# GNN kernel: synchronisation of the tensor engine's chunk loop where it goes from counted chunks to uncounted ones

A Trainium2 kernel in raw Bass, reviewed for correctness before it was run.

## The reference

~~~python
import numpy as np
import jax
import jax.numpy as jnp
def _softmax(x, axis=-1):
    return jax.nn.softmax(x, axis=axis)
def _gelu(x):
    return jax.nn.gelu(x, approximate=True)
def _silu(x):
    return jax.nn.silu(x)
def _sigmoid(x):
    return jax.nn.sigmoid(x)
def _layernorm(x, axis=-1, eps=1e-05):
    m = jnp.mean(x, axis=axis, keepdims=True)
    v = jnp.var(x, axis=axis, keepdims=True)
    return (x - m) / jnp.sqrt(v + eps)
def _scatter_add(tgt, idx, src, axis=0):
    return tgt.at[idx].add(src)
def _segment_sum(src, seg, n):
    return jax.ops.segment_sum(src, seg, n)
kernel_name = 'mk_gnn_preln_d2_gnn_r8_b52c8a'
def setup_inputs(seed: int=0):
    np.random.seed(seed)
    _w = jnp.asarray
    def _rec_inputs():
        import jax
        import jax.numpy as jnp
        _gk = jax.random.key(seed)
        x = -0.0003713 + 1 * jax.random.normal(jax.random.fold_in(_gk, 1), (6250, 128), jnp.float32)
        _s = jax.random.randint(jax.random.fold_in(_gk, 2), (50000,), 0, 6250, jnp.int32)
        _d = jax.random.randint(jax.random.fold_in(_gk, 3), (50000,), 0, 6250, jnp.int32)
        _loop = jnp.arange(6250, dtype=jnp.int32)
        src = jnp.concatenate([_s, _d, _loop])
        dst = jnp.concatenate([_d, _s, _loop])
        _o = jnp.argsort(dst, stable=True)
        src = src[_o]
        dst = dst[_o]
        edge_attr_128 = -4.0964e-05 + 1.00013 * jax.random.normal(jax.random.fold_in(_gk, 11), (106250, 128), jnp.float32)
        edge_weight = jax.random.uniform(jax.random.fold_in(_gk, 13), (106250,), jnp.float32, 0.0, 0.999999)
        return (x, src, dst, edge_attr_128, edge_weight)
    x, src, dst, edge_attr_128, edge_weight = _rec_inputs()
    def _L0_gnn_setup():
        import jax, jax.numpy as jnp
        import numpy as np
        N, E = (12500, 80000)
        D_IN, D_EDGE, D_OUT = (128, 128, 128)
        key = jax.random.key(seed)
        ks = jax.random.split(key, 7)
        x = jax.random.normal(ks[0], (N, D_IN), jnp.float32)
        src = jax.random.randint(ks[1], (E,), 0, N, dtype=jnp.int32)
        dst = jax.random.randint(ks[2], (E,), 0, N, dtype=jnp.int32)
        edge_index = jnp.stack([src, dst], axis=0)
        edge_weight = jax.random.uniform(ks[3], (E,), jnp.float32)
        edge_attr = jax.random.normal(ks[4], (E, D_EDGE), jnp.float32)
        W_msg = jax.random.normal(ks[5], (2 * D_IN + D_EDGE, D_OUT), jnp.float32) / jnp.sqrt(2.0 * D_IN + D_EDGE)
        W_self = jax.random.normal(ks[6], (D_IN, D_OUT), jnp.float32) / jnp.sqrt(float(D_IN))
        return {'x': x, 'edge_index': edge_index, 'edge_weight': edge_weight, 'edge_attr': edge_attr, 'W_msg': W_msg, 'W_self': W_self}
    _L0_gnn_all = _L0_gnn_setup()
    _L0_gnn_in = {k: v for k, v in _L0_gnn_all.items() if k in ('W_msg', 'W_self')}
    del _L0_gnn_all
    def _L1_gnn_setup():
        import jax, jax.numpy as jnp
        import numpy as np
        N = 6250
        E = 200000
        D_IN = 128
        D_HID = 128
        def _sage_conv(x, src, dst, W_l, b_l, W_r, num_nodes):
            msgs = x[src]
            agg = jax.ops.segment_sum(msgs, dst, num_segments=num_nodes)
            cnt = jax.ops.segment_sum(jnp.ones((src.shape[0],), x.dtype), dst, num_segments=num_nodes)
            mean = agg / jnp.maximum(cnt, 1.0)[:, None]
            return mean @ W_l.T + b_l + x @ W_r.T
        key = jax.random.key(seed)
        k_x, k_e, k1, k2, k3, k4 = jax.random.split(key, 6)
        x = jax.random.normal(k_x, (N, D_IN), dtype=jnp.float32)
        edge_index = jax.random.randint(k_e, (2, E), 0, N, dtype=jnp.int32)
        s1 = 1.0 / np.sqrt(D_IN)
        s2 = 1.0 / np.sqrt(D_HID)
        W1_l = jax.random.uniform(k1, (D_HID, D_IN), jnp.float32, -s1, s1)
        b1_l = jnp.zeros((D_HID,), jnp.float32)
        W1_r = jax.random.uniform(k2, (D_HID, D_IN), jnp.float32, -s1, s1)
        W2_l = jax.random.uniform(k3, (D_HID, D_HID), jnp.float32, -s2, s2)
        b2_l = jnp.zeros((D_HID,), jnp.float32)
        W2_r = jax.random.uniform(k4, (D_HID, D_HID), jnp.float32, -s2, s2)
        return {'x': x, 'edge_index': edge_index, 'W1_l': W1_l, 'b1_l': b1_l, 'W1_r': W1_r, 'W2_l': W2_l, 'b2_l': b2_l, 'W2_r': W2_r}
    _L1_gnn_all = _L1_gnn_setup()
    _L1_gnn_in = {k: v for k, v in _L1_gnn_all.items() if k in ('W1_l', 'b1_l', 'W1_r', 'W2_l', 'b2_l', 'W2_r')}
    del _L1_gnn_all
    return {'x': x, 'src': src, 'dst': dst, 'edge_attr_128': edge_attr_128, 'edge_weight': edge_weight, 'L0_gnn_W_msg': _L0_gnn_in['W_msg'], 'L0_gnn_W_self': _L0_gnn_in['W_self'], 'L1_gnn_W1_l': _L1_gnn_in['W1_l'], 'L1_gnn_b1_l': _L1_gnn_in['b1_l'], 'L1_gnn_W1_r': _L1_gnn_in['W1_r'], 'L1_gnn_W2_l': _L1_gnn_in['W2_l'], 'L1_gnn_b2_l': _L1_gnn_in['b2_l'], 'L1_gnn_W2_r': _L1_gnn_in['W2_r']}
def reference(x, src, dst, edge_attr_128, edge_weight, L0_gnn_W_msg, L0_gnn_W_self, L1_gnn_W1_l, L1_gnn_b1_l, L1_gnn_W1_r, L1_gnn_W2_l, L1_gnn_b2_l, L1_gnn_W2_r):
    import jax
    import jax.numpy as jnp
    def _L0_gnn_ref(x, edge_index, edge_weight, edge_attr, W_msg, W_self):
        import jax, jax.numpy as jnp
        import numpy as np
        N, E = (12500, 80000)
        D_IN, D_EDGE, D_OUT = (128, 128, 128)
        src, dst = (edge_index[0], edge_index[1])
        d = x.shape[1]
        W_i, W_j, W_e = (W_msg[:d], W_msg[d:2 * d], W_msg[2 * d:])
        h_i = x @ W_i
        h_j = x @ W_j
        msg = h_i[dst] + h_j[src] + edge_attr @ W_e
        msg = edge_weight[:, None] * msg
        agg = jax.ops.segment_sum(msg, dst, num_segments=x.shape[0])
        return agg + x @ W_self
    def _L1_gnn_ref(x, edge_index, W1_l, b1_l, W1_r, W2_l, b2_l, W2_r):
        import jax, jax.numpy as jnp
        import numpy as np
        N = 6250
        E = 200000
        D_IN = 128
        D_HID = 128
        def _sage_conv(x, src, dst, W_l, b_l, W_r, num_nodes):
            msgs = x[src]
            agg = jax.ops.segment_sum(msgs, dst, num_segments=num_nodes)
            cnt = jax.ops.segment_sum(jnp.ones((src.shape[0],), x.dtype), dst, num_segments=num_nodes)
            mean = agg / jnp.maximum(cnt, 1.0)[:, None]
            return mean @ W_l.T + b_l + x @ W_r.T
        src, dst = (edge_index[0], edge_index[1])
        num_nodes = x.shape[0]
        h = _sage_conv(x, src, dst, W1_l, b1_l, W1_r, num_nodes)
        h = jax.nn.relu(h)
        h = _sage_conv(h, src, dst, W2_l, b2_l, W2_r, num_nodes)
        return jax.nn.log_softmax(h, axis=-1)
    edge_index = jnp.stack([src, dst])
    h = jnp.maximum(_layernorm(x, axis=-1), 0.0)
    x = x + _L0_gnn_ref(h, edge_index, edge_weight, edge_attr_128, L0_gnn_W_msg, L0_gnn_W_self)
    h = jnp.maximum(_layernorm(x, axis=-1), 0.0)
    x = x + _L1_gnn_ref(h, edge_index, L1_gnn_W1_l, L1_gnn_b1_l, L1_gnn_W1_r, L1_gnn_W2_l, L1_gnn_b2_l, L1_gnn_W2_r)
    return x
_drawn_inputs = setup_inputs
def setup_inputs(seed=0):
    import zlib
    import numpy as np
    out = dict(_drawn_inputs(seed))
    spreads = {'L1_gnn_b1_l': (0.0, 0.8), 'L1_gnn_b2_l': (0.0, 0.613)}
    factors = {'L1_gnn_W1_l': 2.858, 'L1_gnn_W2_l': 2.669}
    for name, (base, spread) in spreads.items():
        noise = np.random.default_rng([zlib.crc32(name.encode()), seed]).standard_normal(out[name].shape)
        drawn = base * np.exp(spread * noise) if base else spread * noise
        out[name] = jnp.asarray(drawn.astype(out[name].dtype))
    for name, factor in factors.items():
        out[name] = (out[name] * factor).astype(out[name].dtype)
    return out
~~~

## The kernel before

This version failed with a data race:

~~~text
PsumBankConflict: PSUM bank conflict (core 0): PE WRITE(psW1) and the earlier Activation READ(psW1) both use PSUM bank 7, partitions 0-31, and nothing orders them: the earlier instruction is Activation instruction #1388 and engine PE is only synchronized with Activation instructions through #1382. Two engines may not access one 2048-byte PSUM bank within the same 32-partition quadrant at the same time, reads included and whether or not their bytes overlap (here partitions 0-127 on Activation and 0-0 on PE): the bank is one single-ported RAM per partition and the hardware does not arbitrate. On trn2 the NEFF runs to completion and NRT reports TRAINIUM_NC_ERROR_TYPE_PSUM_COLLISION (NRT_EXEC_COMPLETED_WITH_ERR, code 1004), a colliding read can return corrupted data and a colliding Activation or DVE write is mostly dropped; measured for every pairing of a PE write, an Activation read or write and a DVE read or write in one block, clean across quadrants and across banks. Order the two with a semaphore wait, or put them on different banks. (neuron-cc's scheduler fences such pairs, in a pass concourse does not run; Tile serializes the accesses to each PSUM bank.)
Prior Instruction I-3610 : ACT Activation out=[dt.float16@region_set+57604:[[60266, 128], [50, 49], [1, 10]]] in=[dt.float32@psW1_set+512:[[1024, 128], [1, 49], [49, 10]], 0, 1, 0] func=ActivationFunctionType.Copy  update:S[staged_n]++1
[cut]
~~~

Parts that the change does not touch are left out, as marked.

~~~python
from contextlib import ExitStack
import concourse.bass as bass
from concourse import mybir
P = 128
NODES, EDGES, FEATS = 6250, 106250, 128
BLOCKS = -(-NODES // P)
USED = BLOCKS * P
TILES = 13
CHUNK = P * TILES
CHUNKS = -(-EDGES // CHUNK)
LINE = CHUNKS * TILES
ACC = (BLOCKS + 1) * P
PAD_NODE = ACC - 1
EPS = 1e-5
UNROLL = 7
STEPS = BLOCKS // UNROLL
PARTS = ((0, 4), (4, 3))
KEYS = BLOCKS
GROUP = 5
GCOLS = GROUP * KEYS
GROUPS = 20
NCHUNK = GROUPS * GROUP
BANKS = GROUPS // 2
BCOLS = 2 * GCOLS
HALF = GROUPS // 2
HNODES = HALF * GROUP
COUNTED = 50
HALVES = 2 * COUNTED
SUPER = 7
SNODES = SUPER * HNODES
SUPERS = 14
UNIT = 125
UNITS = 11
DENSE = NODES - UNITS * UNIT
UTILES = 18
UEDGES = UTILES * P
UHALF = UTILES // 2
UGROUPS = UNIT // GROUP
SEGMENTS = ((0, 2), (2, 4), (4, 6), (6, 7))
MIX_AT = {3: 0, 6: 1, 8: 2, 11: 3, 13: 4}
TURN_AT = {4: 0, 7: 1, 9: 2, 12: 3}
UNIT_AT = {2: 0, 3: 1, 4: 2, 6: 3, 7: 4, 8: 5, 9: 6, 11: 7, 12: 8, 13: 9}
POINTS = CHUNKS * GROUPS // P
RECORD = 4
SP_GROUPS = 8
EDGE_WORDS = TILES * FEATS + 2 * TILES
BATCHES = (((0, 4), (4, 7), (7, 10)), ((0, 3), (3, 7), (7, 10)))
NODES_AT = (2, 0)
LATE = STEPS - 2
# ... lines 50 to 54 left out
def gnn_program(nc, x, src, dst, dst_lines, factor_lines, edges, weights, biases, out):
    f32, i32, f16 = mybir.dt.float32, mybir.dt.int32, mybir.dt.float16
    ALU = mybir.AluOpType
    ACT = mybir.ActivationFunctionType
    AX = mybir.AxisListType
    PADDED = CHUNKS * CHUNK
# ... lines 61 to 64 left out
    def scratch(name, shape, dt=f32):
        return nc.dram_tensor(name, shape, dt, kind="Internal").ap()
# ... lines 67 to 75 left out
    with ctx:
        def sb(name, shape, dt=f32):
            return ctx.enter_context(nc.sbuf_tensor(name, shape, dt))
        def ps(name, width=512):
            return ctx.enter_context(nc.psum_tensor(name, [P, width], f32))
        def sem(name):
            return ctx.enter_context(nc.semaphore(name))
# ... lines 83 to 87 left out
        ACCS, ROWS = 3 * ACC, TILES * FEATS
        GATHERED = ACCS + 3 * ROWS + 2 * EDGE_WORDS
        STAGED = KEYS * HNODES // 2
        RING = SUPER * KEYS * HNODES // 2
        POINTERS = CHUNKS * GROUPS
        REGION = max(GATHERED + 2 * STAGED, GATHERED + 2 * POINTERS + 1)
# ... lines 94 to 147 left out
        GW = GCOLS + 1 + P
        GHOTS = 2 * GROUPS
# ... lines 150 to 232 left out
        RUNS = ("main", "general")
# ... lines 234 to 259 left out
        deg_in, inv_made, inv_out = sem("deg_in"), sem("inv_made"), sem("inv_out")
        staged_n = sem("staged_n")
        counts_out = [sem(f"counts_out{h}") for h in range(2)]
        PASSES = (1, 2)
# ... lines 264 to 304 left out
        def main_pairs(engine, step):
            step(0, True, False, True)
            with engine.Fori(1, COUNTED // 2) as i:
                step(i, False, False, True)
            with engine.Fori(COUNTED // 2, CHUNKS // 2 - 1) as i:
                step(i, False, False, False)
            step(CHUNKS // 2 - 1, False, True, False)
        @block.sync
        def _(sp):
# ... lines 314 to 361 left out
            with sp.If(fast):
# ... lines 363 to 365 left out
                for h in range(2):
                    sp.wait_ge(counts_out[h], 16 * COUNTED)
                sp.dma_start(deg_lines, node_rows[1, :].rearrange("(p n) -> p n", p=P)).then_inc(deg_in, 16)
                _, firsts = nc.values_load_multi_w_load_instructions(
# ... lines 370 to 414 left out
            with sp.Else():
                for h in range(2):
                    sp.wait_ge(counts_out[h], 16 * COUNTED)
                for p in range(3):
                    if p == 0:
# ... lines 420 to 511 left out
                for acc in (accA, accE, accN):
                    pool.memset(acc, 0.0).then_inc(acc_zero[1], 1)
                gather(1, 0, (acc_zero[1], 3), table[0])
                for p in (1, 2):
                    pool.wait_ge(mixed[p - 1], BLOCKS)
                    pool.wait_ge(table_out[p], 16)
                    pool.wait_ge(h_turned[p], BLOCKS)
                    if p == 1:
                        pool.wait_ge(halves_lo[1], STEPS)
                    pool.memset(accA[:, :], 0.0).then_inc(acc_zero[1], 1)
                    if p == 1:
                        pool.memset(accN, 0.0).then_inc(acc_zero[1], 1)
                    gather(1, p, (table_out[p], 16), table[p])
        @block.scalar
        def _(act):
            act.wait_ge(consts, 16)
            def deviations(p, i):
                act.wait_ge(var_ready[p], i * UNROLL + UNROLL)
                at = bass.ds(i * UNROLL, UNROLL)
                nc.scalar.activation(std[:, at], meanvar[:, at, 1], ACT.Sqrt, bias=eps_col[:, 0:1]).then_inc(std_ready[p], 1)
            def normal_rows(p, i, to):
                act.wait_ge(norm_ready[p], i + 1)
                for k in range(UNROLL):
                    t = i * UNROLL + k
                    nc.scalar.activation(row(to, t), row(x_sb, t), ACT.Relu, bias=shift[:, bass.ds(t, 1)],
                                         scale=rstd[:, bass.ds(t, 1)]).then_inc(h_ready[p], 1)
            def high_half(p, i):
                at = bass.ds(i * UNROLL, UNROLL)
                act.wait_ge(h_ready[p], i * UNROLL + UNROLL)
                nc.scalar.activation(halves[:, at, 0, :], z_sb[:, at, :], ACT.Copy,
                                     scale=SCALE_1 if p == 1 else scaled[:, 0:1]).then_inc(halves_hi[p], 1)
            for s in range(STEPS + 1):
                if s < STEPS:
                    deviations(0, s)
                if s:
                    normal_rows(0, s - 1, h_sb)
            for t in range(1, POINTS, 2):
                act.wait_ge(lined, t + 1)
                if t > 1:
                    act.wait_ge(line_read[1], t // 2)
                nc.scalar.activation(junk[1], psL[t % 4][:, 0:LINE], ACT.Sign, bias=node_neg[:, t:t + 1], scale=-1.0,
                                     accum_out=in_line[:, t:t + 1])
                nc.scalar.activation(line_no[:, t:t + 1], psL[t % 4][:, LINE:LINE + 1], ACT.Copy).then_inc(line_read[1], 1)
            act.wait_ge(record_made, 4)
            act.wait_ge(parts_f, 4)
            act.wait_ge(unsorted_ready, 1)
            act.wait_ge(span_v, 2)
            with act.Fori(0, STEPS) as i:
                for q, (at, width) in enumerate(PARTS):
                    act.wait_ge(h_turned[0], i * UNROLL + (at + width))
                    nc.scalar.activation(hT[:, bass.ds((i * UNROLL + at) * P, width * P)],
                                         turn_bank[q][:, 0:width * P], ACT.Copy).then_inc(hT_ready[0], width)
            act.wait_ge(record_out, 32)
            act.wait_ge(below_ready, 2)
            load_records(act, 0, 0, SP_GROUPS, GROUPS)
            def keep_nodes(i, b, first, made):
                act.wait_ge(*made)
                if not first:
                    act.wait_ge(node_out[b], i * 16)
                nc.scalar.activation(node_sb[b], ps_nodes, ACT.Copy).then_inc(node_kept, 1)
                act.wait_ge(node_kept, i * 2 + (b + 1))
                act.dma_start(node_rows[:, bass.ds((i * 2 + b) * NCHUNK, NCHUNK)].rearrange("(a r) n -> a r n", a=1),
                              node_sb[b].rearrange("a (r n) -> a r n", r=2)).then_inc(node_out[b], 16)
            def step(i, first, last, dense):
                for b in range(2):
                    c = i * 2 + b
                    if not (last and b == 1):
                        if not (first and b == 0):
                            if dense:
                                act.wait_ge(ghot_ready, c * GHOTS)
                            else:
                                act.wait_ge(own_ready, c * 2)
                        load_records(act, 1 - b, c + 1, SP_GROUPS, GROUPS)
                    if not dense:
                        keep_nodes(i, b, False, (node_made, c - (COUNTED - 1)))
                        continue
                    for m, (lo, hi) in enumerate(BATCHES[b]):
                        act.wait_ge(counted, c * 3 + (m + 1))
                        for k in range(lo, hi):
                            h, at = k // (BANKS // 2), k % (BANKS // 2) * 2 * GROUP
                            if k % (BANKS // 2) == 0 and not (first and b == 0):
                                act.wait_ge(counts_out[h], c * 16)
                            nc.scalar.activation(staged[h][:, :, at:at + 2 * GROUP], psC[(b + m) % 2][k - lo][:, 0:BCOLS].rearrange("p (d a) -> p a d", a=KEYS),
                                                 ACT.Copy).then_inc(staged_n, 1)
                            if k % (BANKS // 2) == BANKS // 2 - 1:
                                act.wait_ge(staged_n, c * BANKS + (k + 1))
                                act.dma_start(counts[bass.ds(c * 2 + h, 1), :, :].rearrange("a p n -> p (a n)"),
                                              staged[h].rearrange("p a d -> p (a d)")).then_inc(counts_out[h], 16)
                        if m == NODES_AT[b]:
                            keep_nodes(i, b, first, (counted, c * 3 + (m + 1)))
            main_pairs(act, step)
            deviations(1, 0)
            with act.Fori(1, STEPS) as i:
                deviations(1, i)
                normal_rows(1, i - 1, z_sb)
                high_half(1, i - 1)
            normal_rows(1, STEPS - 1, z_sb)
            high_half(1, STEPS - 1)
            fast = act.value_load(fast_row[0:1, 0:1], min_val=0, max_val=1)
            with act.Fori(0, STEPS) as i:
                for at, width in PARTS:
                    t = i * UNROLL + at
                    act.wait_ge(mix_read[1], t + width)
                    z = z_sb[:, bass.ds(t, width), :]
                    nc.scalar.activation(z, z, ACT.Relu).then_inc(h_ready[2], width)
            with act.If(fast):
                act.wait_ge(top_v, 6 + len(SEGMENTS))
                with act.Fori(0, STEPS) as i:
                    high_half(2, i)
            for n, (lo, hi) in enumerate(SEGMENTS):
                act.wait_ge(soft_max, n + 1)
                with act.Fori(lo, hi) as i:
                    for k in range(UNROLL):
                        t = i * UNROLL + k
                        nc.scalar.activation(hT[:, bass.ds(t * P, P)], row(z_sb, t), ACT.Exp,
                                             bias=shift[:, bass.ds(t, 1)], accum_out=rstd[:, bass.ds(t, 1)]).then_inc(soft_exp, 1)
                act.wait_ge(soft_exp, hi * UNROLL)
                nc.scalar.activation(std[:, lo * UNROLL:hi * UNROLL], rstd[:, lo * UNROLL:hi * UNROLL], ACT.Ln).then_inc(soft_ln, 1)
                if hi < STEPS:
                    nc.scalar.activation(table_mark[:, n:n + 1], eps_col[0:1, 0:1], ACT.Exp)
        @block.tensor
        def _(pe):
            pe.wait_ge(consts, 16)
            pe.wait_ge(span_v, 2)
            nc.tensor.transpose(psS[0:1, 0:P], line_min[:, :], ident[:, :]).then_inc(span_t, 1)
            nc.tensor.transpose(psS[0:1, P:2 * P], line_max[:, :], ident[:, :]).then_inc(span_t, 1)
            def turn(p, lo, hi):
                for s in range(lo, hi):
                    for q, (at, width) in enumerate(PARTS):
                        first = s * UNROLL + at
                        pe.wait_ge(h_ready[p], first + width)
                        if s:
                            pe.wait_ge(hT_ready[p], first + width - UNROLL)
                        for n in range(width):
                            last = nc.tensor.transpose(turn_bank[q][:, n * P:(n + 1) * P], (h_sb if p == 0 else z_sb)[:, first + n, :], ident[:, :])
                        last.then_inc(h_turned[p], width)
            TERMS = {0: ((accA, W_J), (accE, W_E), (accN, W_I)),
                     1: ((hT, W1_R), (accA, W1_L)), 2: ((hT, W2_R), (accA, W2_L))}
            def products(s, q, terms, bank):
                at, width = PARTS[q]
                for n in range(width):
                    columns = slice((s * UNROLL + at + n) * P, (s * UNROLL + at + n + 1) * P)
                    for k, (frm, w) in enumerate(terms):
                        last = nc.tensor.matmul(bank[:, n * FEATS:(n + 1) * FEATS], frm[:, columns], w_sb[:, w, :],
                                                start=(k == 0), stop=(k == len(terms) - 1))
                return last
            def mix(p, s):
                for q, (at, width) in enumerate(PARTS):
                    if s:
                        pe.wait_ge(mix_read[p], (s - 1) * UNROLL + at + width)
                    products(s, q, TERMS[p], psB[q]).then_inc(mixed[p], width)
            pe.wait_ge(parts_f, 4)
            pe.wait_ge(picks, 1)
            for t in range(POINTS):
                if t == 3:
                    pe.wait_ge(span_v, 4)
                    nc.tensor.matmul(psN[:, 0:CHUNKS], ones[0:1, :], base_f[0:1, :], start=True, stop=True).then_inc(span_t, 1)
                    pe.wait_ge(windows, 4)
                if t >= 4:
                    pe.wait_ge(line_read[t % 2], t // 2 - 1)
                for lo, hi in ((0, 512), (512, LINE + 1)):
                    for n in range(2):
                        last = nc.tensor.matmul(psL[t % 4][:, lo:hi], row_pick[:, t, :], dst_parts[n][:, lo:hi],
                                                start=(n == 0), stop=(n == 1))
                last.then_inc(lined, 1)
            pe.wait_ge(below_v, 1)
            for t in range(POINTS):
                nc.tensor.transpose(below_bank(t), below_f[:, t:t + 1], ident[:, :]).then_inc(below_t, 1)
            pe.wait_ge(unsorted_ready, 1)
            nc.tensor.transpose(psE[0:1, 0:P], unsorted[:, :], ident[:, :]).then_inc(test_t, 1)
            pe.wait_ge(below_ready, 2)
            turn(0, 0, STEPS)
            pe.wait_ge(hT_ready[0], BLOCKS)
            pe.wait_ge(const_in, 32)
            for s in range(STEPS):
                for q, (at, width) in enumerate(PARTS):
                    if s >= 2:
                        pe.wait_ge(own_read, (s - 2) * UNROLL + at + width)
                    for n in range(width):
                        t = s * UNROLL + at + n
                        last = nc.tensor.matmul(psB[s % 2 * 2 + q][:, n * FEATS:(n + 1) * FEATS], hT[:, t * P:(t + 1) * P], w_sb[:, W_SELF, :],
                                                start=True, stop=True)
                    last.then_inc(own_made, width)
            pe.wait_ge(own_read, BLOCKS)
            pe.wait_ge(fast_ready, 1)
            def sum_kind(n, lhs):
                for j in range(TILES):
                    last = nc.tensor.matmul(psA[:, n * P:(n + 1) * P], lhs(j), onehot[:, j, :], start=(j == 0), stop=(j == TILES - 1))
                return last
            def node_sums(c, first):
                pe.wait_ge(own_ready, c * 2 + 2)
                if not first:
                    pe.wait_ge(node_kept, c)
                nc.tensor.matmul(ps_nodes[:, 0:NCHUNK], ones[:, 0:1], own_weight, start=True, stop=True)
                return nc.tensor.matmul(ps_nodes[:, NCHUNK:2 * NCHUNK], ones_h[:, 0:1], own_hot,
                                        start=True, stop=True)
            def main_step(i, first, last, dense):
                for b in range(2):
                    c = i * 2 + b
                    if not dense:
                        node_sums(c, False).then_inc(node_made, 1)
                    pe.wait_ge(meta_in[0][b], (i + 1) * 16)
                    pe.wait_ge(hot_ready[0], c + 1)
                    sum_kind(1, lambda j: attr[b][:, j, :])
                    pe.wait_ge(rows_in[0][b], (i + 1) * (16 * TILES))
                    sum_kind(0, lambda j: rows[b][:, j, :]).then_inc(win_done[0], 1)
                    if not dense:
                        continue
                    for m, (lo, hi) in enumerate(BATCHES[b]):
                        banks = psC[(b + m) % 2]
                        free = (BATCHES[b][m - 2][1] if m >= 2 else BATCHES[1 - b][m + 1][1] - BANKS)
                        if not (first and b == 0 and m < 2):
                            pe.wait_ge(staged_n, c * BANKS + free)
                        if m == NODES_AT[b]:
                            node_sums(c, first and b == 0)
                        if b == 1 and m == 1:
                            pe.wait_ge(node_kept, c + 1)
                        for k in range(lo, hi):
                            if k % (BANKS // 2) == 0:
                                pe.wait_ge(ghot_ready, c * GHOTS + (k // (BANKS // 2) + 1) * (GHOTS // 2))
                            for h in range(2):
                                keys, residues = ghot(2 * k + h)
                                done = nc.tensor.matmul(banks[k - lo][:, h * GCOLS:(h + 1) * GCOLS], residues, keys, start=True, stop=True)
                        done.then_inc(counted, 1)
            main_pairs(pe, main_step)
            pe.wait_ge(staged_n, COUNTED * BANKS)
            pe.wait_ge(node_kept, CHUNKS)
            fast = pe.value_load(fast_row[0:1, 0:1], min_val=0, max_val=1)
            def mix_first():
                for s in range(STEPS + 2):
                    if s < STEPS:
                        pe.wait_ge(sums_ready[0], s + 1)
                        for q, (at, width) in enumerate(PARTS):
                            if s >= 2:
                                pe.wait_ge(mix_read[0], (s - 2) * UNROLL + at + width)
                            products(s, q, TERMS[0], psB[s % 2 * 2 + q]).then_inc(mixed[0], width)
                    if 2 <= s < LATE + 2:
                        turn(1, s - 2, s - 1)
                pe.wait_ge(mix_read[0], BLOCKS)
            def sum_super(p, k):
                r = k % 2
                pe.wait_ge(ring_in[p][r], (k // 2 + 1) * 16)
                pe.wait_ge(super_read[p], k + 1)
                tiles = ring[r].rearrange("p (c a d) -> p c a d", c=SUPER, a=KEYS)
                for a in range(BLOCKS):
                    if a % UNROLL == 0 and k == 0:
                        pe.wait_ge(halves_lo[p], a // UNROLL + 1)
                    for n in range(2):
                        last = nc.tensor.matmul((psA, psE)[r][:, 0:SNODES].rearrange("p (c d) -> p c d", c=SUPER), halves[:, a, n, :], tiles[:, :, a, :],
                                                start=(a == 0 and n == 0), stop=(a == BLOCKS - 1 and n == 1))
                last.then_inc(super_done[p], 1)
            def sum_unit(p, u):
                for b in range(2):
                    pe.wait_ge(unit_rows_in[p][b], (u + 1) * (16 * UHALF))
                    if b == 0:
                        pe.wait_ge(unit_hot_ready[p], u + 1)
                    for j in range(UHALF):
                        last = nc.tensor.matmul(ps_unit[:, 0:2 * FEATS], unit_hot[:, b * UHALF + j, :],
                                                unit_rows[b][:, j, :, :].rearrange("p h f -> p (h f)"),
                                                start=(b == 0 and j == 0), stop=(b == 1 and j == UHALF - 1))
                    last.then_inc(unit_used[p], 1)
            def turn_unit(p, u):
                pe.wait_ge(unit_kept[p], 2 * u + 2)
                if u:
                    pe.wait_ge(unit_added[p], u)
                nc.tensor.transpose(ps_turned[:, 0:P], unit_mean[:, :], ident[:, :]).then_inc(unit_turned[p], 1)
            with pe.If(fast):
                pe.wait_ge(added[0], CHUNKS + 1)
                mix_first()
                for p in PASSES:
                    for k in range(SUPERS):
                        sum_super(p, k)
                        if k - 1 in UNIT_AT:
                            turn_unit(p, UNIT_AT[k - 1])
                        if k in UNIT_AT:
                            sum_unit(p, UNIT_AT[k])
                        if k == 0:
                            if p == 1:
                                turn(1, LATE, STEPS)
                            else:
                                turn(2, STEPS - 1, STEPS)
                            pe.wait_ge(hT_ready[p], BLOCKS)
                        if k in MIX_AT:
                            mix(p, MIX_AT[k])
                        if p == 1 and k in TURN_AT:
                            turn(2, TURN_AT[k], TURN_AT[k] + 1)
                    turn_unit(p, UNITS - 2)
                    pe.wait_ge(unit_added[p], 5)
                    mix(p, STEPS - 2)
                    pe.wait_ge(super_read[p], SUPERS + 2)
                    for q in range(2):
                        products(STEPS - 1, q, TERMS[p][:1], ps_rest[q]).then_inc(rested[p], 1)
                    if p == 1:
                        turn(2, 4, 5)
                    sum_unit(p, UNITS - 1)
                    turn_unit(p, UNITS - 1)
                    if p == 1:
                        turn(2, 5, 6)
                    pe.wait_ge(unit_added[p], UNITS)
                    for q, (at, width) in enumerate(PARTS):
                        pe.wait_ge(mix_read[p], (STEPS - 2) * UNROLL + at + width)
                        products(STEPS - 1, q, TERMS[p][1:], psB[q]).then_inc(mixed[p], width)
                    if p == 1:
                        pe.wait_ge(mix_read[1], BLOCKS)
                        pe.wait_ge(top_v, 1 + len(SEGMENTS))
                        nc.tensor.transpose(psB[0][0:1, 0:P], top_col[:, :], ident[:, :]).then_inc(top_t, 1)
                        pe.wait_ge(top_v, 2 + len(SEGMENTS))
                        nc.tensor.matmul(psB[0][:, 0:1], ones[0:1, :], top_one[0:1, 0:1], start=True, stop=True).then_inc(top_t, 1)
                        pe.wait_ge(top_v, 4 + len(SEGMENTS))
            with pe.Else():
                def sum_window(p, b):
                    sums = [(0, lambda j: rows[b][:, j, :])] + [(1, lambda j: attr[b][:, j, :])] * (p == 0) + [(2, lambda j: ones[:, :])] * (p < 2)
                    for n, lhs in sums:
                        last = sum_kind(n, lhs)
                    return last
                wins = pe.alloc_register("pe_wins")
                pe.reg_mov(wins, 0)
                def segment_sums(p):
                    def step(i, first, last):
                        for b in range(2):
                            c = i * 2 + b
                            more = pe.value_load(win_row[0:1, bass.ds(c, 1), 0:1].rearrange("a c n -> a (c n)"), min_val=0, max_val=BLOCKS)
                            def window():
                                pe.reg_add(wins, wins, 1)
                                count = pe.snap(wins, min_val=1, max_val=3 * CHUNKS * BLOCKS)
                                pe.wait_ge(rows_in[1][b], (i + (p * CHUNKS // 2 + 1)) * (16 * TILES))
                                if p == 0:
                                    pe.wait_ge(meta_in[1][b], (i + 1) * 16)
                                pe.wait_ge(hot_ready[1], count)
                                return sum_window(p, b)
                            with pe.If(more):
                                with pe.Fori(0, more) as w:
                                    window().then_inc(win_done[1], 1)
                            window().then_inc(win_done[1], 1)
                    step(0, True, False)
                    with pe.Fori(1, CHUNKS // 2) as i:
                        step(i, False, False)
                segment_sums(0)
                mix_first()
                turn(1, LATE, STEPS)
                pe.wait_ge(hT_ready[1], BLOCKS)
                for p in (1, 2):
                    segment_sums(p)
                    pe.wait_ge(sums_ready[p], 1)
                    for s in range(STEPS):
                        mix(p, s)
                    if p == 1:
                        turn(2, 0, STEPS)
                        pe.wait_ge(mix_read[1], BLOCKS)
                        pe.wait_ge(hT_ready[2], BLOCKS)
        @block.vector
        def _(dve):
            chain = [0]
            def settle(instruction):
                chain[0] += 1
                instruction.then_inc(v_self, 1)
                dve.wait_ge(v_self, chain[0])
            def stats_of(p, s):
                if s >= 2:
                    dve.wait_ge(var_ready[p], (s - 1) * UNROLL)
                for t in range(s * UNROLL, (s + 1) * UNROLL):
                    nc.vector.bn_stats(stats[:, t % (2 * UNROLL), :], x_sb[:, t, :]).then_inc(stats_ready[p], 1)
                dve.wait_ge(stats_ready[p], (s + 1) * UNROLL)
                for t in range(s * UNROLL, (s + 1) * UNROLL):
                    nc.vector.bn_aggr(meanvar[:, t, :], stats[:, t % (2 * UNROLL), :]).then_inc(var_ready[p], 1)
            def scales_of(p, s):
                at = slice(s * UNROLL, (s + 1) * UNROLL)
                dve.wait_ge(std_ready[p], s + 1)
                settle(nc.vector.reciprocal(rstd[:, at], std[:, at]))
                nc.vector.scalar_tensor_tensor(out=shift[:, at], in0=meanvar[:, at, 0], scalar=-1.0, in1=rstd[:, at],
                                               op0=ALU.mult, op1=ALU.mult).then_inc(norm_ready[p], 1)
            nc.vector.memset(prev_line[0:1, :], 0).then_inc(v_self, 1)
            chain[0] += 1
            for s in range(STEPS):
                dve.wait_ge(x_in[s], 16)
                stats_of(0, s)
                if s:
                    scales_of(0, s - 1)
            scales_of(0, STEPS - 1)
            dve.wait_ge(line_in, 48)
            settle(nc.vector.tensor_tensor(prev_line, line_now, prev_line, ALU.subtract))
            nc.vector.tensor_scalar(part_i[0], prev_line, -P, None, ALU.bitwise_and).then_inc(parts_i, 1)
            nc.vector.tensor_scalar(part_i[1], prev_line, P - 1, None, ALU.bitwise_and).then_inc(parts_i, 1)
            nc.vector.tensor_copy(line_first[:, :], line_now[:, 0:1]).then_inc(lines_f, 1)
            dve.wait_ge(consts, 16)
            dve.wait_ge(lines_f, 1)
            settle(nc.vector.memset(line_first[0:1, :], -1.0))
            settle(nc.vector.tensor_scalar(line_lo[:, :], point_first[:, :], line_first[:, 0:1], -1.0, ALU.subtract, ALU.mult))
            bc = [P, POINTS, P]
            nc.vector.tensor_tensor(row_pick, iota_step.unsqueeze(1).to_broadcast(bc), line_lo[:, :].unsqueeze(2).to_broadcast(bc),
                                    ALU.is_gt).then_inc(picks, 1)
            nc.vector.memset(dst_parts[0][:, LINE:LINE + 1], 0.0).then_inc(parts_f, 1)
            settle(nc.vector.memset(dst_parts[1][:, LINE:LINE + 1], 1.0))
            nc.vector.memset(dst_parts[1][0:1, LINE:LINE + 1], 0.0).then_inc(parts_f, 1)
            settle(nc.vector.tensor_scalar(node_f[:, :], point_first[:, :], part_col[:, 0:1], None, ALU.add))
            nc.vector.tensor_scalar(node_neg[:, :], node_f[:, :], -0.5, None, ALU.add).then_inc(picks_base, 1)
            nc.vector.tensor_reduce(line_min[:, :], line_now, AX.X, ALU.min).then_inc(span_v, 1)
            nc.vector.tensor_reduce(line_max[:, :], line_now, AX.X, ALU.max).then_inc(span_v, 1)
            nc.vector.tensor_scalar(work_b, src_line, P - 1, None, ALU.bitwise_and).then_inc(parts_i, 1)
            settle(nc.vector.tensor_scalar(work_a, src_line, P.bit_length() - 1, None, ALU.arith_shift_right))
            nc.vector.scalar_tensor_tensor(out=record_sb[:, :, 0], in0=line_now, scalar=float(KEYS), in1=work_a,
# ... lines 913 to 1276 left out
def kernel(x, src, dst, edge_attr_128, edge_weight, L0_gnn_W_msg, L0_gnn_W_self, L1_gnn_W1_l, L1_gnn_b1_l,
# ... lines 1278 to 1305 left out
    aps = [nc.dram_tensor(k, a.shape, mybir.dt.from_np(a.dtype), kind="ExternalInput").ap() for k, a in arrays.items()]
    out = nc.dram_tensor("out", (BLOCKS * P, FEATS), mybir.dt.float32, kind="ExternalOutput").ap()
# ... lines 1308 to 1311 left out
~~~

## The change

The main loop walks 64 edge chunks. For the first 50 the tensor engine also forms count matrices in the `psC` banks, which the scalar engine stages to SBUF as fp16, while per-node sums pass through `ps_nodes` in one of the same banks. The later chunks need only window sums and node sums, so their node sums are issued first. The revision makes the tensor engine wait until all staged copies have completed before it writes node sums in an uncounted chunk.

~~~diff
--- before.py
+++ after.py
@@ -708,8 +708,9 @@
             def main_step(i, first, last, dense):
                 for b in range(2):
                     c = i * 2 + b
                     if not dense:
+                        pe.wait_ge(staged_n, COUNTED * BANKS)
                         node_sums(c, False).then_inc(node_made, 1)
                     pe.wait_ge(meta_in[0][b], (i + 1) * 16)
                     pe.wait_ge(hot_ready[0], c + 1)
                     sum_kind(1, lambda j: attr[b][:, j, :])
~~~

## The check

The check is the build for the chip, then a run in the instruction-level simulator with its race detector on. The run must end, and the outputs must be finite and agree with the reference within bounds. The ways it can end:

A. it passes
B. a data race: two accesses to the same memory (SBUF, PSUM or DRAM) that nothing orders, a PSUM bank conflict among them
C. a semaphore race: a wait that different increments can meet, or an increment or clear that is not ordered with a wait and can change what the wait sees
D. deadlock or hang: instructions wait on each other for ever, whether the build finds the cycle, the simulator stops, or the run times out
E. NaN or inf turns up in an output or on the way
F. wrong values: finite, but they differ from the reference by more than the check allows
G. a read of memory that was never written or still holds another tile's data, or an access out of bounds
H. the build refuses the kernel: no space, an operand or instruction that the hardware rules do not allow, or a check of the builder such as low-precision accumulation
I. the chip stops the program with an error

## The review, before the run

**The reported conflict.** The reader's output offset is 57604 fp16 elements. `GATHERED` is 27572 words, so `staged[0]` starts at 55144 and `staged[1]` at 57594. The copy therefore goes to `staged[1]` at column 10, which is k = 6. In an odd chunk, k = 6 falls in batch (3, 7) on `psC[0]`, fourth bank. That bank is the second half of `psW1`, and the one-partition `ps_nodes` shares it.

Chunk 49 is the last counted chunk. In it the tensor engine's last `staged_n` wait is 49*10 + 3 = 493, and it also waits for `node_kept` 50. The k = 6 copy is increment 497, so neither wait covers it. Counting scalar instructions from the `keep_nodes` copy (node DMA, k=3, k=4, counts DMA, k=5, k=6) gives a distance of 6, which matches #1382 against #1388. The fault is the step from chunk 49 to chunk 50.

**The new wait.** `staged_n` is raised only by the staging activations, 10 per counted chunk over c = 0..49. The total is 500 = `COUNTED * BANKS`, and the value is reached only when every copy is done. At c = 50 this covers k = 6 and the three later copies. For c = 51..63 it is already met.

**Deadlock.** The staging of chunk 49 needs `counted` up to 150, `counts_out` from chunk 48 and its own `node_kept`. The tensor engine issues the last chunk 49 batch before it reaches the new wait. The records for chunk 50 were requested at the start of the scalar engine's chunk 49. Nothing there needs tensor work from chunk 50, so no cycle is seen.

**`ps_nodes` in counted chunks.**
- Even chunks write it at m = 2 after `staged_n` reaches c*10+4, which includes the fourth bank.
- Odd chunks write it at m = 0 after `node_kept` >= c, and that bank's previous content was the node sum.
- Odd m = 1 reuses the bank after `pe.wait_ge(node_kept, c + 1)`.
- The next even m = 0 waits for c*10-3, which covers k = 6 of the chunk before.

**`ps_nodes` in uncounted chunks.** `node_made` is 1 at c = 50, and the scalar engine waits for `c - (COUNTED - 1)` = 1. The next node sum waits for `node_kept` >= 51, the increment of that copy. For c = 50, `node_out[0]` must reach 25*16, and 25 even chunks have sent theirs. Counts agree through c = 63.

**Record buffers at the transition.** At c = 50 the scalar engine loads buffer 1, which chunk 49 used, after only `own_ready` 100. It has already passed `counted` 150, which required all of chunk 49's `ghot_ready`, so it is ordered. The sync engine's half is not shown. The earlier run reached `own_ready` 102 without a report there, which is mild evidence of safety.

**Least trusted: the uncounted loop in the parts not shown.** At c = 51 the tensor engine rewrites `psA` after `hot_ready[0]` with no `ghot_ready` wait in between. The vector engine's read of `psA` for chunk 50 must therefore precede the increment of `hot_ready`, or that of `own_ready` for which `node_sums` waits. The single `onehot` buffer makes that order natural, since it can be refilled only after `win_done`. Likewise `own_hot` and `own_weight` must not be rewritten before `node_sums` has read them. Issuing node sums ahead of `win_done` helps here. The failing run stopped before these trips.

**Numerics and operands.** The change adds a wait and no data operation. Each node matmul is a single `start=True, stop=True` group in disjoint columns, so the bank-wide clear of written bits that the Trainium skill's PSUM page describes harms nothing. After the loop, the existing `staged_n` and `node_kept` waits guard reuse of the banks.

Chances: A 0.72, B 0.13, C 0.02, D 0.04, E 0.01, F 0.05, G 0.01, H 0.01, I 0.01.

Forecast: A.

## The result

The version failed with a data race.

~~~text
RaceCondition: Single-core race (core 0)
READ(region) without proper synchronization with prior op WRITE(region) which is DVE instruction #3726, but this READ is only synchronized with DVE instructions through #3723.
Prior Instruction I-11999 : DVE TensorScalarPtr wait:S[super_done1]>=6 out=[dt.float32@region_set+1750:[[30133, 128], [1, 350]]] in=[dt.float32@psAE_set+512:[[1024, 128], [1, 350]], 0.00048828125, dt.float32@region_set+18781:[[30133, 128], [1, 350]]] op0=AluOpType.mult reverse0=False op1=AluOpType.mult reverse1=False apply_transpose=False is_tensor_scalar_addr=False is_scalar_tensor_tensor=True is_tensor_tensor_scan=False negate_second_output=False  update:S[super_read1]++1
Current Instruction I-6272 :  PE Matmult out=[dt.float32@psW0_set+768:[[1024, 128], [1, 128]]] in=[dt.float32@w_sb_set+512:[[1024, 128], [1, 128]], dt.float32@region_set+1664:[[30133, 128], [1, 128]]] start_tensor_calc=False stop_tensor_calc=True tile_size=(128, 128) tile_position=(0, 0)  update:S[mixed1]+=3
~~~

## The repair

A later version passed the same check. Against the failing version:

~~~diff
--- before.py
+++ after.py
@@ -787,25 +787,26 @@
                         if k in UNIT_AT:
                             sum_unit(p, UNIT_AT[k])
                         if k == 0:
                             if p == 1:
                                 turn(1, LATE, STEPS)
                             else:
                                 turn(2, STEPS - 1, STEPS)
                             pe.wait_ge(hT_ready[p], BLOCKS)
                         if k in MIX_AT:
+                            pe.wait_ge(super_read[p], -(-(MIX_AT[k] + 1) * UNROLL * P // SNODES) + 2)
                             mix(p, MIX_AT[k])
                         if p == 1 and k in TURN_AT:
                             turn(2, TURN_AT[k], TURN_AT[k] + 1)
                     turn_unit(p, UNITS - 2)
-                    pe.wait_ge(unit_added[p], 5)
+                    pe.wait_ge(unit_added[p], UNITS - 1)
+                    pe.wait_ge(super_read[p], SUPERS + 2)
                     mix(p, STEPS - 2)
-                    pe.wait_ge(super_read[p], SUPERS + 2)
                     for q in range(2):
                         products(STEPS - 1, q, TERMS[p][:1], ps_rest[q]).then_inc(rested[p], 1)
                     if p == 1:
                         turn(2, 4, 5)
                     sum_unit(p, UNITS - 1)
                     turn_unit(p, UNITS - 1)
                     if p == 1:
                         turn(2, 5, 6)
                     pe.wait_ge(unit_added[p], UNITS)
~~~

## Which parts matter

Each of these was run through the same check:

- only the part of the repair at lines 796 to 796 (from `mix(p, MIX_AT[k])`) of the failing version: passed the check
- only the part of the repair at lines 800 to 802 (from `pe.wait_ge(unit_added[p], 5)`) of the failing version: failed with a data race, as before

## Why

**The fault** is outside the changed lines, in the fast branch after the chunk loop. The tensor engine can start a `mix` before the vector engine has finished the last columns of `accA` that it reads.

**The two instructions.** `SNODES = SUPER * HNODES` is 7*50 = 350, so super k fills `accA` columns 350k to 350k+349. The prior write goes to region_set+1750 for 350 elements and waits on `super_done1>=6`. It is super 5 of pass 1, columns 1750 to 2099.

The matmul reads region_set+1664 for 128 elements, and 1664 = 13*128. Tile 13 is step 1, second part, n = 2. The `start_tensor_calc=False stop_tensor_calc=True` flags and the update of `mixed1` by 3 fit the `accA` term of `mix(1, 1)`. The overlap is columns 1750 to 1791, 42 of them.

**The count.** `MIX_AT = {3: 0, 6: 1, 8: 2, 11: 3, 13: 4}` puts `mix(1, 1)` at k = 6, after `sum_super(1, 6)`. That function waits `pe.wait_ge(super_read[p], k + 1)`. The wait frees a result bank: `psA` and `psE` alternate, so super k needs super k-2 to have been read.

The final wait on `SUPERS + 2` implies two increments before the supers' own. A value of 7 then means five supers read, or 1750 finished columns. Step 1 needs columns up to 1791, hence six supers and a value of 8. No `super_read` wait stands between `sum_super` and `mix`.

All five entries are short by one in the same way:

| k | step | waited | needed |
|---|---|---|---|
| 3 | 0 | 4 | 5 |
| 6 | 1 | 7 | 8 |
| 8 | 2 | 9 | 10 |
| 11 | 3 | 12 | 13 |
| 13 | 4 | 14 | 15 |

At k = 3, 8 and 13 a `turn_unit` runs just before, since k-1 is in `UNIT_AT`, and its `unit_kept` wait may cover the missing super. At k = 6 and 11 there is none. This fits the report at step 1 rather than step 0. The vector engine's code there is left out, so it is an inference.

**The reviewed change** did its own job as far as the run shows. The PSUM conflict is not reported again and the run reaches pass 1. The new fault was there before; the earlier run stopped first.

**The repair.** The line before `mix(p, MIX_AT[k])` waits for ceil((step+1)*896/350) + 2, which is 5, 8, 10, 13 and 15. That is the increment raised by the vector instruction writing the last columns needed. It is a cure: the wait orders the write before the read. The value is k+2, and the super it needs, k-1, was issued a trip earlier. Alone it passed the check, so it closed no cycle there.

The second hunk raises the `unit_added` wait and moves the `SUPERS + 2` wait ahead of `mix(p, STEPS - 2)`. Alone it failed as before, and the first hunk passed without it, so it is not what clears this failure. The old `unit_added` value of 5 was already implied, because `turn_unit(p, UNITS - 2)` waits for 9.

**Not settled:** what orders `mix(p, STEPS - 2)` after super 13 without the second hunk; the first hunk's wait for 15 at k = 13 already covers super 12. The run with only the first hunk shows that something does. Which wait gave the synchronisation through #3723 is also not shown.

## On a chip

It could do harm: the engines run independently, and the Trainium skill's architecture overview calls unsynchronised access to the same memory a real hazard. The reported matmul, had it run ahead, would use up to 42 columns of old `accA` contents and give wrong values. Nothing shown tells whether the timing would ever let it, since the tensor engine first works through super 6 while the vector engine finishes super 5 and whatever the left-out code puts ahead of it.

## The review in hindsight

The review's account of the PSUM conflict and of the new wait stands, and the run agrees. It went wrong in taking that cure for the whole kernel. It noted "The failing run stopped before these trips" but applied this only to the uncounted chunks. Everything after `main_pairs(pe, main_step)` was equally untested, and the review closed it with "After the loop, the existing `staged_n` and `node_kept` waits guard reuse of the banks." That checks bank reuse at the exit and nothing in the passes that follow.

It gave B 0.13, with the doubt placed on `psA`, `own_hot` and `own_weight`, which was the wrong place.

The printed tensor code was enough to raise the suspicion. `sum_super` waits for `k + 1`, the end of the pass waits for `SUPERS + 2`, and `mix` waits only on `mix_read`. Comparing (k-1)*350 finished columns with (`MIX_AT[k]`+1)*896 gives 1750 against 1792 at k = 6, and a shortfall at every other entry. Whether the left-out vector code covered some of these could not be read, but k = 6 and k = 11 have no `turn_unit` wait just before them.

## What to carry to other kernels

When a fix clears the first reported race, the code after that point is still unproven; review it as if it were new. A wait that frees a buffer for reuse says that an older result has been consumed, and the newest result needs a higher count. Where producer and consumer cut the same array into different sizes, here 350 and 896 columns, work out for every trip the last column read and the semaphore value that covers it.
